# A change to a kernel

A Trainium2 kernel in raw Bass. Each change is traced through the code before it is run; then its result is given, and at the end why.

## The inputs

From the reference program:

~~~python
kernel_name = 'mk_adaln_ffn_d4_seqx_r8_fb1cd3'
~~~

The reference program's inputs, by name, type and shape:

~~~text
x: float32 [4, 256, 256]
fside_BxSxS_0: float32 [4, 256, 256]
cond_512: float32 [4, 64]
L0_cond_w: float32 [256]
L0_cond_u: float32 [256]
L0_ffn_w_gate: float32 [1024, 256]
L0_ffn_w_up: float32 [1024, 256]
L0_ffn_w_down: float32 [256, 1024]
L1_cond_w: float32 [256]
L1_cond_u: float32 [256]
L1_ffn_rw1: float32 [256, 128]
L1_ffn_rw2: float32 [128, 8]
L1_ffn_w1: float32 [8, 256, 1024]
L1_ffn_b1: float32 [8, 1024]
L1_ffn_w2: float32 [8, 1024, 256]
L1_ffn_b2: float32 [8, 256]
L2_cond_w: float32 [256]
L2_cond_u: float32 [256]
L2_ffn_wq_gate: int32 [704, 256]
L2_ffn_s_gate: float32 [704]
L2_ffn_wq_up: int32 [704, 256]
L2_ffn_s_up: float32 [704]
L2_ffn_wq_down: int32 [256, 704]
L2_ffn_s_down: float32 [256]
L3_cond_w: float32 [256]
L3_cond_u: float32 [256]
L3_ffn_ln_w: float32 [256]
L3_ffn_ln_b: float32 [256]
L3_ffn_W1: float32 [1024, 256]
L3_ffn_b1: float32 [1024]
L3_ffn_W2: float32 [256, 1024]
L3_ffn_b2: float32 [256]
~~~

## The kernel

This version passes the check below. Parts that the changes do not touch are left out, as marked.

~~~python
from contextlib import ExitStack
import concourse.bass as bass
from concourse import mybir
P = 128
ALU = mybir.AluOpType
ACT = mybir.ActivationFunctionType
F32 = mybir.dt.float32
F32R = mybir.dt.float32r
BF16 = mybir.dt.bfloat16
I32 = mybir.dt.int32
I16 = mybir.dt.int16
U32 = mybir.dt.uint32
AX = mybir.AxisListType
MAGIC = 1.5 * 2.0 ** 23
def bass_adaln_ffn_stack(nc: bass.Bass, A, out: bass.AP):
    B, S, C = A["x_bsc"].shape[0], 256, 256
    NT = B * S
    T = NT // P
    KC = C // P
# ... lines 20 to 22 left out
    E = A["moe_w1"].shape[0]
# ... lines 24 to 29 left out
    NB = C // 32
    RING = 3
    TILES = (2 * NT + E) // P + E
    with ExitStack() as ctx:
        def sb(name, shape, dt=F32):
            return ctx.enter_context(nc.sbuf_tensor(name, shape, dt))
        def sem(name):
            return ctx.enter_context(nc.semaphore(name))
        x = sb("x", [P, T, C])
        with nc.sbuf_tensor("y2r", [P, 2, 2, KC, 256], F32R) as y2r:
            pass
        v = sb("v", [P, KC, NT])
        with nc.sbuf_tensor("qgu", [P, 2, KC, HQ], F32R) as qgu:
            pass
        ek = sb("ek", [P, KC, NT])
        ekv = sb("ekv", [P, KC, NT])
        g = sb("g", [P, 2, KC, NT])
        y1 = sb("y1", [P, T, C])
        scr = sb("scr", [P, 7360])
        nf, nb, df, db, gv = (scr[:, i * NT:(i + 1) * NT] for i in range(5))
        decay = scr[:, 5 * NT:6 * NT + 1]
        template = scr[:, 6 * NT + 8:7 * NT + 9]
        ratio = sb("ratio", [P, 2, KC, NT])
        yT = sb("yT", [P, KC, NT])
# ... lines 54 to 59 left out
        identf = sb("identf", [P, P])
        identb = sb("identb", [P, P], BF16)
        pick = sb("pick", [P, P], BF16)
        onesf = sb("onesf", [P, P])
# ... lines 64 to 81 left out
        decay0 = [decay, big[:, 9216:9216 + NT + 1], decay, decay]
        silu0 = big[:, 15360:16384].rearrange("p (b n) -> p b n", b=2)
        W2_AT = KC * HI
        EW = W2_AT + IC * C
        hT = [yT[:, k].rearrange("p (c t) -> p c t", c=IC) for k in range(2)]
        W1_AT = RING * EW + NT
# ... lines 88 to 90 left out
        gcT = big[0:2 * E, RING * EW:RING * EW + NT]
        yr = [y1[:], g[:, 0].rearrange("p k (a c) -> p (k a) c", c=C)]
        qgu_i = scr[:, 0:3072].bitcast(I32).rearrange("p (m k h) -> p m k h", m=2, k=KC)
# ... lines 94 to 96 left out
        brf = scr[:, 5120:6400]
        lnb = scr[:, 6400:6656]
        br = scr[:, 6656:7296].bitcast(BF16)
        G = T // 2
# ... lines 101 to 127 left out
        wscale = small[:, 62:65]
        rw1 = sb("rw1", [P, KC, P])
        rw2 = sb("rw2", [P, E])
        cb = sb("cb", [2 * E, C])
        xg = sb("xg", [P, 3, C])
        ygT = sb("ygT", [P, 2, KC, P])
        nident = ygT[:, 0, 0]
        yo = sb("yo", [P, 2, C])
        squares0 = [xg[:, j // 2].bitcast(BF16)[:, (j % 2) * C:(j % 2 + 1) * C] for j in range(6)] + \
                   [yo[:, 0].bitcast(BF16)[:, j * C:(j + 1) * C] for j in range(2)]
# ... lines 138 to 144 stand in the diff
        mask = small[:, 320:448].rearrange("p (t k e) -> p t k e", t=T, k=2)
        nmask = small[:, 448:576].rearrange("p (t k e) -> p t k e", t=T, k=2)
        top = small[:, 576:592].rearrange("p (k t) -> p k t", k=2)
        idx = small[:, 592:608].rearrange("p (k t) -> p k t", k=2)
        act_e = small[:, 608:624].rearrange("p (k e) -> p k e", k=2)
        iota_e = small[:, 624:632]
        iota99 = small[:, 632:640]
        rmax = small[:, 640:648]
        rsum = small[:, 648:656]
        gc = small[:, 656:784].rearrange("p (t m e) -> p t m e", t=T, m=2)
        tmp64 = small[:, 784:848].rearrange("p (t e) -> p t e", t=T)
# ... lines 156 to 162 stand in the diff
        slot_of = sb("slot_of", [P, 3, 2 * T])
        in_slot = yT[:, 0].bitcast(BF16).rearrange("p (n q) -> p n q", n=2 * T)
        in_tile = yT[:, 1, 0:T * TILES].bitcast(BF16).rearrange("p (n j) -> p n j", n=2 * T)
# ... lines 166 to 171 stand in the diff
        tbase = small[:, 88:96]
        iota_t = sb("iota_t", [P, TILES])
        tcmp = sb("tcmp", [P, TILES, E])
        ex3 = small[:, 864:1120].rearrange("p (k n) -> p k n", k=4)
# ... lines 176 to 191 stand in the diff
            stat_sq stat_max stat_tok pow_ready scale_ready q_magic q_tr qT_ready gu_ready
            silu_ready z_ready sq2 amax2 rms2_in rms2_pow scale2 q2_magic q2_tr q2T_ready
            down_ready x_l0 sig1 yT_ready rh_ready rh_gelu logits lg_shift lg_exp masks_ready             gate_ready gcT_tr gcT_ready ps1_ready ps2_ready bias_ready l1_done             w3q w3t w3_copy l2_int xt2_tr sig2 y2_ready y2h_ready y2T_ready gu2_ready silu2_ready h2_ready down2 x_l2             r3_tr r3_copy sig3 y3_ready var3 pow3 hq3 hq3_tr hq3T u3_ready a3_ready g3_ready q3_ready
            q3_tr q3T_ready d3_ready ob_ready x_done stored w3_copy2 r3_copy2 bias_added br_ready b1_ready ld_b1 b1_turned b1s_ready w1_ready y1_stored a_ready b_ready rows_ps rows_ready ek_free zero_row""".split()
# ... lines 196 to 202 stand in the diff
            turns += [(p, c) for c in range(HC2)]
            if p == 0:
                turns += ["x1", "x2"]
            elif p + 2 < G:
                turns += [f"x{p + 2}"]
        bias_banks = (3, 4, 5, 7)
        def bank_of(turn):
            return ps[turns.index(turn) % 3]
        def freed(turn):
            n = turns.index(turn) - 3
# ... lines 213 to 216 left out
        def tile_cols(i):
            return slice(i * P, (i + 1) * P)
        def down_bank(i):
            return ps[4][:, 0:C] if i == T - 1 else ps[2][:, (i % 2) * C:(i % 2 + 1) * C]
# ... lines 221 to 224 left out
        def transpose_w3(pe, te):
            pe.wait_ge(s["w3q"], 2)
            for b in range(4):
                bank = ps[b][:].bitcast(BF16)
                for j in range(8):
                    if b < 2:
                        src = w3q[:, 0, j * C + b * P:j * C + (b + 1) * P]
# ... lines 232 to 237 left out
        def _(sp):
            sp.dma_start(cond[:], A["cond"].unsqueeze(0).to_broadcast([P, B, A["cond"].shape[1]])).then_inc(s["ld_small"], 16)
            sp.dma_start(wu[:], A["wu_cols"]).then_inc(s["ld_small"], 16)
            kT = A["kT"].rearrange("(k p) t -> p k t", p=P)
            sp.dma_start(v[:, 0], kT[:, 0]).then_inc(s["ld_v"], 16)
            sp.dma_start(v[:, 1], kT[:, 1]).then_inc(s["ld_v1"], 16)
            for m, n in enumerate(("gateT", "upT")):
                sp.dma_start(wgu[:, m], A[n].rearrange("(k p) h -> p k h", p=P)).then_inc(s["ld_wgu"], 16)
            sp.dma_start(wd, A["downT"].rearrange("(c p) n -> p c n", p=P)).then_inc(s["ld_wd"], 16)
            sp.dma_start(x[:], A["x_bsc"].rearrange("b (s p) c -> p (b s) c", p=P)).then_inc(s["ld_x"], 16)
            sp.dma_start(rw1[:], A["rw1"].rearrange("(k p) n -> p k n", p=P)).then_inc(s["ld_router"], 16)
            sp.dma_start(rw2[:], A["rw2"]).then_inc(s["ld_router"], 16)
            sp.dma_start(cb[E:2 * E, :], A["moe_b2"]).then_inc(s["ld_b2"], 16)
            sp.dma_start(sgu, A["s_gu"]).then_inc(s["ld_sgu"], 16)
            sp.wait_ge(s["zeroed"], 1)
            sp.dma_start(Y1[0:1, :], zeros[0:1, :]).then_inc(s["zero_row"], 16)
            sp.wait_ge(s["x_l0"], T)
            sp.dma_start(b1r, A["moe_b1"]).then_inc(s["ld_b1"], 16)
            for e in range(E):
                if e == RING:
                    sp.wait_ge(s["table_ready"], 1)
                if e >= RING:
                    last = sp.value_load(table[0:1, 2 * TILES + e - RING:2 * TILES + e - RING + 1], min_val=1, max_val=TILES)
                    sp.wait_ge(s["ps2_ready"], last)
                at = (e % RING) * EW
                sp.dma_start(big[:, at:at + W2_AT].rearrange("p (k i) -> p k i", k=KC),
                             A["moe_w1"][e].rearrange("(k p) i -> p k i", p=P)).then_inc(s["ld_w"], 16)
# ... lines 265 to 270 stand in the diff
                sp.dma_start(out_v[:, i], x[:, i]).then_inc(s["stored"], 16)
            sp.wait_ge(s["stored"], 16 * T)
        @block.gpsimd
        def _(pool):
            gp = nc.gpsimd
            steps = [0]
            def link(ins):
                steps[0] += 1
                ins.then_inc(s["pool_step"], 1)
                pool.wait_ge(s["pool_step"], steps[0])
            gp.memset(zeros[:], 0.0).then_inc(s["zeroed"], 1)
            gp.memset(tri[:], 1.0)
            gp.memset(reset, 1.0)
            gp.memset(identf[:], 0.0)
            gp.memset(nident, 0.0)
            gp.memset(onesf[:], 1.0)
            gp.memset(magic[:, 0:1], MAGIC)
            gp.memset(magic[:, 1:2], -MAGIC)
            gp.memset(pexp, -0.5)
            for w in (decay0[0], decay0[1], template):
                gp.memset(w[:, 0:NT + 1:S], 0.0)
            link(gp.iota(cand[:, 0, :].bitcast(I32), pattern=[[1, E]], base=0, channel_multiplier=0))
            gp.tensor_copy(iota_e, cand[:, 0, :].bitcast(I32))
            link(gp.iota(crow_i[:].bitcast(I32), pattern=[[0, 1]], base=0, channel_multiplier=1))
            gp.tensor_copy(iota_p[:, 0:1], crow_i[:].bitcast(I32))
            link(gp.iota(rowi[:, 0:1].bitcast(I32), pattern=[[0, 1]], base=1, channel_multiplier=1))
# ... lines 297 to 303 stand in the diff
            gp.affine_select(out=tri[:], in_=tri[:], compare_op=ALU.is_gt, fill=0.0, base=0,
                             pattern=[[1, P]], channel_multiplier=-1)
            gp.memset(reset.rearrange("p (e t) -> p e t", t=T)[:, :, 0:1], 0.0).then_inc(s["iota_done"], 1)
            link(gp.affine_select(out=identf[:], in_=identf[:], compare_op=ALU.not_equal, fill=1.0, base=0,
                                  pattern=[[-1, P]], channel_multiplier=1))
            gp.affine_select(out=nident, in_=nident, compare_op=ALU.not_equal, fill=-1.0, base=0,
                             pattern=[[-1, P]], channel_multiplier=1)
            gp.tensor_copy(identb[:], identf[:]).then_inc(s["consts"], 1)
            def power(i, src_sem, n, dst, src, dst_sem):
                pool.wait_ge(src_sem, n)
                gp.tensor_tensor(dst, src, pexp[:, 0:dst.shape[1]], ALU.pow).then_inc(dst_sem, 1)
            power(0, s["stat_tok"], 1, r_, ss, s["pow_ready"])
            for q in range(T // 2):
                power(q, s["rms2_in"], q + 1, r_[:, 2 * q:2 * q + 2], ss[:, 2 * q:2 * q + 2], s["rms2_pow"])
            for b in range(T // 2):
                pool.wait_ge(s["y1_ready"], b + 1)
                gp.dma_start(Y1[1 + 2 * b * P:1 + (2 * b + 2) * P, :].rearrange("(t p) c -> p t c", p=P),
                             y1[:, 2 * b:2 * b + 2]).then_inc(s["y1_stored"], 16)
# ... lines 322 to 356 stand in the diff
        def _(act):
            sc = nc.scalar
            steps = [0]
            def link(ins):
                steps[0] += 1
                ins.then_inc(s["act_step"], 1)
                act.wait_ge(s["act_step"], steps[0])
            act.wait_ge(s["ld_small"], 32)
            link(sc.activation(ew[:], wu[:, 0], ACT.Exp))
            link(sc.activation(ew[:], ew[:], ACT.Exp, scale=-1.0))
# ... lines 367 to 486 left out
            for h in range(2):
                for k in range(KC):
                    act.wait_ge(s["y1_tr"], 2 * h + k + 1)
# ... lines 490 to 500 left out
            def copy_w1(j):
                at = act.value_load(table[0:1, j:j + 1], min_val=0, max_val=(RING - 1) * EW)
                landed = act.value_load(table[0:1, TILES + j:TILES + j + 1], min_val=32, max_val=32 * E)
                act.wait_ge(s["ld_w"], landed)
                if j >= 3:
                    act.wait_ge(s["ps1_ready"], 2 * (j - 3) + 2)
                elif j == 2:
                    act.wait_ge(s["y1_stored"], 16 * (T // 2))
                sc.activation(w1c[j % 3], big[:, bass.ds(at, W2_AT)], ACT.Copy).then_inc(s["w1_ready"], 1)
            act.wait_ge(s["table_ready"], 1)
# ... lines 511 to 513 left out
            def copy_xT(j):
                act.wait_ge(s["xt_ready"], j + 1)
                if j >= 2:
                    act.wait_ge(s["ps1_ready"], 2 * (j - 1))
                sc.activation(ygT[:, j % 2].rearrange("p k t -> p (k t)"), ps[0][:, 0:C], ACT.Copy).then_inc(s["xt_copy"], 1)
            def gelu_tile(j):
                if j >= 2:
                    act.wait_ge(s["ps2_ready"], j - 1)
                for c in range(IC):
                    if c % 4 == 0:
                        act.wait_ge(s["ps1_ready"], 2 * j + c // 4 + 1)
                    ins = sc.activation(hT[j % 2][:, c], ps[1 + 2 * (j % 2) + c // 4][:, (c % 4) * P:(c % 4 + 1) * P], ACT.Gelu,
                                        bias=b1s[:, c, j:j + 1])
                    if c % 4 == 3:
                        ins.then_inc(s["h1_ready"], 1)
            def store_yo(j):
                act.wait_ge(s["ps2_ready"], j + 1)
# ... lines 531 to 538 stand in the diff
            copy_w1(1)
            def load_w3():
                act.wait_ge(s["ek_free"], 1)
                act.dma_start(w3nat[0].rearrange("p (c k) -> p c k", c=HC3),
                              A["w3a"].rearrange("(p c) k -> p c k", c=HC3)).then_inc(s["ld_w3"], 16)
                act.dma_start(w3nat[1].rearrange("p (c k) -> p c k", c=KC),
                              A["w3b"].rearrange("(c p) k -> p c k", p=P)).then_inc(s["ld_w3"], 16)
            def load_l2():
                for m, n in enumerate(("q_gateT", "q_upT")):
                    act.dma_start(qgu_i[:, m], A[n].rearrange("(k p) h -> p k h", p=P)).then_inc(s["ld_l2"], 16)
                act.dma_start(qd.bitcast(I32), A["q_downT"].rearrange("(c p) n -> p c n", p=P)).then_inc(s["ld_l2"], 16)
            def load_rows():
                act.wait_ge(s["ratio_ready"], 4)
                for dst, n in ((sdrow, "s_down"), (lnw, "ln_w"), (lnb, "ln_b"), (brf[:, 0:H3], "b3a"), (brf[:, H3:H3 + C], "b3b")):
                    act.dma_start(dst, A[n].unsqueeze(0).to_broadcast([P, A[n].shape[0]])).then_inc(s["ld_l3rows"], 16)
            for j in range(TILES):
                if j == 15:
                    load_w3()
                elif j == 17:
                    load_rows()
                elif j == 18:
# ... lines 560 to 619 left out
            def copy_ob(i):
# ... lines 621 to 623 left out
                sc.activation(ob[i % 2], ps[7][:, 0:C], ACT.Copy).then_inc(s["ob_ready"], 1)
            act.wait_ge(s["ld_sgu"], 16)
# ... lines 626 to 628 left out
            for p in range(G + 2):
                if 1 <= p <= G:
                    sigmoid_l3(p - 1)
                if p >= 1 and p + 1 < G:
# ... lines 633 to 635 left out
                if p < G:
# ... lines 637 to 639 left out
                if p < G:
# ... lines 641 to 643 left out
                if p >= 1 and p + 1 < G:
                    head_y2(p + 1)
                if p < G:
# ... lines 647 to 651 left out
                if 1 <= p <= G:
# ... lines 653 to 657 left out
                if 1 <= p <= G:
# ... lines 659 to 661 left out
        def _(dve):
            ve = nc.vector
            steps = [0]
            def link(ins):
                steps[0] += 1
                ins.then_inc(s["dve_step"], 1)
                dve.wait_ge(s["dve_step"], steps[0])
# ... lines 669 to 671 left out
            dve.wait_ge(s["ld_small"], 32)
            link(ve.tensor_reduce(tf[:, 0], cond[:], AX.X, ALU.add))
            ve.tensor_scalar(tf[:, 0], tf[:, 0], -1.0, 80.0, ALU.mult, ALU.min).then_inc(s["tf_sum"], 1)
            dve.wait_ge(s["ld_v"], 16)
# ... lines 676 to 686 left out
            def sweep(n, of_den, back=None):
# ... lines 688 to 699 left out
                if not back:
                    ve.tensor_tensor_scan(fwd, decay0[n][:, 0:NT], src, 0.0, ALU.mult, ALU.add).then_inc(s["swept"], 1)
                if back is not False:
                    ve.tensor_tensor_scan(bwd[:, ::-1], decay0[n][:, NT:0:-1], src[:, ::-1], 0.0,
# ... lines 704 to 718 left out
            def newton(n):
# ... lines 720 to 722 left out
                link(ve.scalar_tensor_tensor(d, d, 2.0, r0[n], ALU.subtract, ALU.mult))
            def y0_of(n):
                d = dc[n]
                dve.wait_ge(s["num_ps"], n + 1)
                for h in range(2):
                    c = slice(h * 512, (h + 1) * 512)
# ... lines 729 to 734 left out
            def rt1_of(n, b, src):
                c = slice((n % KC) * P, (n % KC + 1) * P)
                return ve.scalar_tensor_tensor(rt1[:, 2 * b:2 * b + 2, c], dc[n % 2][:, b * 256:(b + 1) * 256].rearrange("p (t c) -> p t c", t=2),
                                               tf[:, 0, b:b + 1], src.rearrange("p (t c) -> p t c", t=2), ALU.mult, ALU.mult)
            def late_ratio(n):
# ... lines 740 to 742 left out
                ve.tensor_tensor_scan(df, decay[:, 0:NT], ek[:, k], 0.0, ALU.mult, ALU.add)
                ve.tensor_tensor_scan(db[:, ::-1], decay[:, NT:0:-1], ek[:, k, ::-1], 0.0, ALU.mult, ALU.add)
                ve.tensor_tensor_scan(num, decay[:, 0:NT], ekv[:, k], 0.0, ALU.mult, ALU.add)
                ve.tensor_tensor_scan(nb[:, ::-1], decay[:, NT:0:-1], ekv[:, k, ::-1], 0.0, ALU.mult, ALU.add)
                dve.wait_ge(s["euk_ready"], n + 1)
                link(ve.tensor_tensor(gk, gk, ek[:, k], ALU.subtract))
# ... lines 749 to 759 left out
                for b in range(B):
                    c = slice(b * S, (b + 1) * S)
                    ins = ve.scalar_tensor_tensor(num[:, c], df[:, c], tf[:, 3, b:b + 1], num[:, c], ALU.mult, ALU.mult)
                ins.then_inc(s["ratio_ready"], 1)
                dve.wait_ge(s["ratio_ready"], n - 3)
# ... lines 765 to 771 left out
            link(ve.tensor_scalar(wmean, ps[7][:, 0:3], 1.0 / (C * H0), 1e-5, ALU.mult, ALU.max))
# ... lines 773 to 785 left out
            for h in range(2):
                ve.tensor_reduce(amax[:, 4 * h:4 * h + 4], y0t[:, 4 * h:4 * h + 4], AX.X, ALU.max,
# ... lines 788 to 791 left out
            ve.tensor_scalar(ss, ss, 1.0 / C, 1e-6, ALU.mult, ALU.add).then_inc(s["stat_tok"], 1)
# ... lines 793 to 801 left out
            int8_scale(slice(0, T), 1)
# ... lines 803 to 805 left out
            def q0T_of(q):
                dve.wait_ge(s["q_tr"], q + 1)
                ve.tensor_scalar(q0T[:, :, q * 256:(q + 1) * 256],
                                 ps[4 + (q + 2) % 4][:].rearrange("p (k t) -> p k t", k=KC), MAGIC, None,
                                 ALU.subtract).then_inc(s["qT_ready"], 1)
# ... lines 811 to 818 left out
            def amax_z(i):
                dve.wait_ge(s["z_ready"], 2 * i + 2)
                ve.tensor_reduce(amax[:, i:i + 1], z[:, i % 4], AX.X, ALU.max,
# ... lines 822 to 836 left out
            link(ve.scalar_tensor_tensor(dc[0], dc[0], 2.0, r0[2], ALU.subtract, ALU.mult))
            dve.wait_ge(s["ld_x"], 16)
            for p in range(T // 2):
                a, b = 2 * p, 2 * p + 1
                c = slice(a, a + 2)
# ... lines 842 to 855 left out
                elif p == 2:
# ... lines 857 to 861 left out
                elif p <= 2:
# ... lines 863 to 869 left out
                elif p == 1:
# ... lines 871 to 878 left out
            for b in range(T // 2):
# ... lines 880 to 882 left out
                elif b == 2:
# ... lines 884 to 886 left out
                ve.tensor_tensor(yb, yb, rt1[:, 2 * b:2 * b + 2], ALU.mult).then_inc(s["y1_ready"], 1)
# ... lines 888 to 893 left out
            link(ve.tensor_reduce(rmax, l_ps, AX.X, ALU.max))
            ve.tensor_tensor(lg, l_ps, rmax.unsqueeze(2).to_broadcast([P, T, E]), ALU.subtract).then_inc(s["lg_shift"], 1)
            dve.wait_ge(s["lg_exp"], 1)
            link(ve.tensor_reduce(rsum, pr, AX.X, ALU.add))
# ... lines 898 to 901 left out
            for k in range(2):
                link(ve.tensor_reduce(top[:, k], pr, AX.X, ALU.max))
                link(ve.tensor_tensor(cand, pr, top[:, k].unsqueeze(2).to_broadcast([P, T, E]), ALU.is_equal))
                link(ve.scalar_tensor_tensor(cand, cand, -99.0, io_99, ALU.mult, ALU.add))
                link(ve.tensor_reduce(idx[:, k], cand, AX.X, ALU.min))
# ... lines 907 to 911 left out
            dve.wait_ge(s["cum_ready"], 1)
            cum_ps, tot_ps = ps[3][:, 0:T * E], ps[3][:, T * E:2 * T * E]
            link(ve.tensor_tensor_scan(incl, reset, tot_ps, 0.0, ALU.mult, ALU.add))
            link(ve.tensor_tensor(offs, incl, tot_ps, ALU.subtract))
            link(ve.tensor_tensor(offs, offs, cum_ps, ALU.add))
            link(ve.tensor_scalar(nti, incl.rearrange("p (e t) -> p e t", t=T)[:, :, T - 1], 1.0 / P, 0.5 + 1.0 / 512, ALU.mult, ALU.add))
            link(ve.tensor_scalar(nti, nti, MAGIC, MAGIC, ALU.add, ALU.subtract))
            link(ve.tensor_tensor_scan(tend, onesf[:, 0:E], nti, 0.0, ALU.mult, ALU.add))
            link(ve.tensor_tensor(tbase, tend, nti, ALU.subtract))
            link(ve.tensor_scalar(tbase, tbase, float(P), None, ALU.mult))
            link(ve.scalar_tensor_tensor(slot, offs, 1.0, tbase.unsqueeze(2).to_broadcast([P, E, T]), ALU.add, ALU.add))
# ... lines 923 to 929 stand in the diff
            ve.scalar_tensor_tensor(slot_of[:, 1], slot_of[:, 0], -float(P), flat, ALU.mult, ALU.add)
            link(ve.tensor_tensor(in_tile, iota_t[:].unsqueeze(1).to_broadcast([P, 2 * T, TILES]),
                                  slot_of[:, 0].unsqueeze(2).to_broadcast([P, 2 * T, TILES]), ALU.is_equal))
            ve.tensor_tensor(holds[:, :, 0], in_tile, iota_i[:].rearrange("p k t -> p (k t)").unsqueeze(2).to_broadcast([P, 2 * T, TILES]), ALU.mult)
            ve.tensor_scalar(holds[:, :, 1], in_tile, iota_p[:, 1:2], None, ALU.mult).then_inc(s["b_ready"], 1)
            for k in range(2):
                c = slice(k * T, (k + 1) * T)
                ve.tensor_tensor(in_slot[:, c], iota_r[:].unsqueeze(1).to_broadcast([P, T, P]),
                                 slot_of[:, 1, c].unsqueeze(2).to_broadcast([P, T, P]), ALU.is_equal).then_inc(s["a_ready"], 1)
            link(ve.tensor_tensor(tcmp[:], iota_t[:].unsqueeze(2).to_broadcast([P, TILES, E]),
                                  tend.unsqueeze(1).to_broadcast([P, TILES, E]), ALU.is_ge))
            link(ve.tensor_reduce(te_[:, 0], tcmp[:], AX.X, ALU.add))
            link(ve.tensor_scalar(te_[:, 0], te_[:, 0], float(E - 1), None, ALU.min))
            link(ve.tensor_scalar(te_[:, 1], te_[:, 0], float(RING), -float(RING), ALU.is_ge, ALU.mult))
            link(ve.tensor_scalar(te_[:, 2], te_[:, 0], 2.0 * RING, -float(RING), ALU.is_ge, ALU.mult))
            link(ve.tensor_tensor(te_[:, 1], te_[:, 1], te_[:, 2], ALU.add))
            link(ve.tensor_tensor(te_[:, 1], te_[:, 1], te_[:, 0], ALU.add))
            ve.tensor_scalar(table[:, 0:TILES], te_[:, 1], float(EW), None, ALU.mult)
            ve.tensor_scalar(table[:, TILES:2 * TILES], te_[:, 0], 32.0, 32.0, ALU.mult, ALU.add)
            ve.tensor_scalar(of_tile[:], te_[:, 0], iota_p[:, 0:1], None, ALU.is_equal)
            ve.tensor_copy(table[:, 2 * TILES:], tend).then_inc(s["table_ready"], 1)
# ... lines 951 to 960 stand in the diff
            link(ve.tensor_tensor(gate, gate, tmp64, ALU.add))
            link(ve.tensor_reduce(act_e, ps[7][:, 0:2 * T * E].rearrange("p (t k e) -> p k e t", t=T, k=2), AX.X, ALU.add))
            link(ve.tensor_scalar(act_e, act_e, 1.0, None, ALU.min))
            for k in range(2):
                link(ve.tensor_tensor(nmask[:, :, k], nmask[:, :, k], act_e[:, k].unsqueeze(1).to_broadcast([P, T, E]), ALU.mult))
                link(ve.tensor_tensor(nmask[:, :, k], nmask[:, :, k], top[:, k].unsqueeze(2).to_broadcast([P, T, E]), ALU.mult))
            link(ve.tensor_tensor(coef, nmask[:, :, 0], nmask[:, :, 1], ALU.add))
            ve.tensor_tensor(gate, gate, coef, ALU.add).then_inc(s["gate_ready"], 1)
            def block_scales(n=64, ex3=ex3):
                link(ve.tensor_scalar(ex3[:, 0, 0:n].bitcast(I32), ex3[:, 0, 0:n].bitcast(I32), 0x7F800000, None, ALU.bitwise_and))
# ... lines 971 to 975 left out
            dve.wait_ge(s["ld_w3"], 32)
            for m in range(2):
                w3v = w3nat[m].rearrange("p (n j) -> p n j", j=32)
                half = ex_w[m][:, 1].unsqueeze(2).to_broadcast([P, 64, 32])
                link(ve.tensor_reduce(ex_w[m][:, 0], w3v, AX.X, ALU.max, apply_absolute_value=True))
# ... lines 981 to 983 left out
                ve.tensor_tensor(w3q[:, m].rearrange("p (n j) -> p n j", j=32), w3v, half, ALU.subtract).then_inc(s["w3q"], 1)
            dve.wait_ge(s["ld_l2"], 48)
            dve.wait_ge(s["w3q"], 2)
            ve.tensor_scalar(qgu[:], qgu_i, 128.0, None, ALU.subtract)
            dve.wait_ge(s["ld_l3rows"], 16 * 5)
            ve.scalar_tensor_tensor(qd, qd.bitcast(I32), 128.0, sdrow.unsqueeze(1).to_broadcast([P, HC2, C]),
                                    ALU.subtract, ALU.mult).then_inc(s["l2_int"], 1)
            for b in range(2):
                dve.wait_ge(s["w3t"], b + 1)
                ve.tensor_copy(w3T[:, 0, b * 1024:(b + 1) * 1024], ps[b][:].bitcast(BF16)).then_inc(s["w3_copy"], 1)
            for b in range(2):
                dve.wait_ge(s["r3_tr"], b + 1)
                ve.tensor_copy(r3t[:, 2 * b:2 * b + 2].rearrange("p t c -> p (t c)"), ps[4 + b][:]).then_inc(s["r3_copy"], 1)
            dve.wait_ge(s["br_ready"], 1)
            ve.tensor_copy(b1t.rearrange("p (r i) -> p r i", r=HC3),
                           br[:, 0:H3].rearrange("p (i r) -> p r i", r=HC3)).then_inc(s["b1_ready"], 1)
            def pair(w, p):
                return w[:, 2 * p:2 * p + 2].rearrange("p t c -> p (t c)")
            def combine(p):
# ... lines 1003 to 1009 stand in the diff
            def scale_y2(p):
                dve.wait_ge(s["sig2"], p + 1)
                c = slice(256 * p, 256 * (p + 1))
                ve.tensor_tensor(yT[:, :, c], yT[:, :, c], ratio[:, 0, :, c], ALU.mult).then_inc(s["y2_ready"], 1)
            def rest_y2(p):
                dve.wait_ge(s["y2h_ready"], p + 1)
                c = slice(256 * p, 256 * (p + 1))
                if p >= 2:
                    dve.wait_ge(s["gu2_ready"], HC2 * (p - 1))
                ve.tensor_tensor(y2r[:, p % 2, 1], yT[:, :, c], y2r[:, p % 2, 0].bitcast(F32), ALU.subtract).then_inc(s["y2T_ready"], 1)
# ... lines 1020 to 1043 left out
            def norm_apply(p):
                for t in range(2):
                    ins = ve.scalar_tensor_tensor(xh[:, t], res[:, 2 * p + t], mv3[:, 2 * p + t, 0:1], lnw, ALU.subtract, ALU.mult)
# ... lines 1047 to 1051 left out
            def norm_scales(p):
                hb3 = hb.rearrange("p t (n j) -> p (t n) j", j=32)
                link(ve.tensor_reduce(ex3[:, 0, 0:16], hb3, AX.X, ALU.max, apply_absolute_value=True))
                link(block_scales(16))
            def norm_quant(p):
# ... lines 1057 to 1062 left out
                ve.tensor_tensor(hq[p % 2].rearrange("p t (n j) -> p (t n) j", j=32), xh3,
                                 ex3[:, 1, 0:16].unsqueeze(2).to_broadcast([P, 16, 32]), ALU.subtract).then_inc(s["hq3"], 1)
# ... lines 1065 to 1068 left out
            def gelu_scales(i):
                dve.wait_ge(s["g3_ready"], i + 1)
                top3 = ex3[:, 0, 0:32]
                link(ve.tensor_reduce(top3, gl3[i % 2].rearrange("p (r n q) -> p n r q", r=HC3, q=4), AX.XY, ALU.max, apply_absolute_value=True))
                link(ve.tensor_scalar(top3.bitcast(I32), top3.bitcast(I32), 0x7F800000, None, ALU.bitwise_and))
                link(ve.tensor_scalar(top3, top3, 2.0 ** -120, None, ALU.max))
                bits = top3.bitcast(I32).unsqueeze(2).to_broadcast(by_block)
                ve.tensor_scalar(inverse.bitcast(I16).rearrange("p (n q) -> p n q", q=4), bits, -1.0 / 65536, 260.0 * 128, ALU.mult, ALU.add)
                link(ve.tensor_scalar(unit.bitcast(I16).rearrange("p (n q) -> p n q", q=4), bits, 1.0 / 65536, -6.0 * 128, ALU.mult, ALU.add))
            def gelu_quant(i):
# ... lines 1079 to 1082 left out
                link(ve.tensor_scalar(t, t, MAGIC, MAGIC, ALU.add, ALU.subtract))
# ... lines 1084 to 1094 left out
            dve.wait_ge(s["ld_sgu"], 16)
# ... lines 1096 to 1098 left out
            for p in range(G + 2):
                if 1 <= p <= G:
                    add_l2(p - 1)
                if 3 <= p <= G:
                    finish_tile(2 * p - 5)
                if 1 <= p <= G:
                    norm_stats(p - 1)
                if p >= 1 and p + 1 < G:
                    scale_y2(p + 1)
                if p < G:
# ... lines 1109 to 1111 left out
                if 1 <= p <= G:
                    norm_apply(p - 1)
                if p < G:
                    gate_l2(p, 1)
                if 1 <= p <= G:
                    norm_scales(p - 1)
                if p < G:
                    gate_l2(p, 2)
                if p >= 1 and p + 1 < G:
                    rest_y2(p + 1)
                if 1 <= p <= G:
                    norm_quant(p - 1)
                if p < G:
                    gate_l2(p, 3)
                if 2 <= p <= G:
# ... lines 1127 to 1129 left out
                if p < G:
# ... lines 1131 to 1134 left out
                if 1 <= p <= G:
# ... lines 1136 to 1140 left out
                if p + 2 < G:
# ... lines 1142 to 1145 left out
        def _(pe):
            te = nc.tensor
            def add_up(bank, n, part, of_den, tiles):
# ... lines 1149 to 1151 left out
                if part == 0:
                    pe.wait_ge(s["ek_ready" if of_den else "ekv_ready"], k + 1)
                elif part == 1:
                    pe.wait_ge(s["euk_ready" if of_den else "gv0_ready"], n + 1)
                else:
                    pe.wait_ge(s["swept"], 4 * n + (part - 1) + (0 if of_den else 2))
                src, unit = ((minus, nident), (plus, identf[:]), (fwd, identf[:]), (bwd, identf[:]))[part]
                for i in tiles:
                    at = i - tiles[0]
                    ins = te.matmul(ps[bank + at // 4][:, (at % 4) * P:(at % 4 + 1) * P], src[:, tile_cols(i)], unit,
                                    start=(part == 0 and at % 4 == 0), stop=(part == 3 and at % 4 == 3))
                if part == 3:
                    ins.then_inc(s["den_ps" if of_den else "num_ps"], 1)
            def add_all(bank, n, of_den, tiles=tuple(range(T))):
                for part in range(4):
                    add_up(bank, n, part, of_den, tiles)
# ... lines 1168 to 1171 left out
            te.matmul(ps[7][:, 0:3], onesf[:], wsum, start=True, stop=True).then_inc(s["wabs_sum"], 1)
# ... lines 1173 to 1178 left out
            for part in range(3):
                add_up(2, 2, part, False, tuple(range(T)))
# ... lines 1181 to 1190 left out
            def turn_y0(q):
                for i in (2 * q, 2 * q + 1):
                    pe.wait_ge(s["q_magic"], i + 1)
                    for k in range(KC):
                        ins = te.transpose(ps[4 + (q + 2) % 4][:, k * 256 + (i % 2) * P:k * 256 + (i % 2 + 1) * P],
                                           y0t[:, i, k * P:(k + 1) * P], identf[:])
                ins.then_inc(s["q_tr"], 1)
            def turn(i):
                pe.wait_ge(s["q2_magic"], i + 1)
                for h in range(2):
                    if i >= 1:
                        pe.wait_ge(s["q2T_ready"], 2 * i - 1 + h)
                    for c in range(4):
                        ins = te.transpose(ps[h][:, c * P:(c + 1) * P], z[:, i % 4, (4 * h + c) * P:(4 * h + c + 1) * P], identf[:])
# ... lines 1205 to 1225 left out
            for p in range(1, T // 2):
# ... lines 1227 to 1233 left out
                elif p == 2:
# ... lines 1235 to 1258 left out
            def ratio_to_tokens(l, bank, dst_sem):
                for i in range(T):
                    for k in range(KC):
                        ins = te.transpose(ps[bank + i // 2][:, (i % 2) * C + k * P:(i % 2) * C + (k + 1) * P],
                                           ratio[:, l % 2, k, tile_cols(i)], identf[:])
# ... lines 1264 to 1266 left out
            for h in range(2):
                pe.wait_ge(s["y1_ready"], 2 * h + 2)
                for k in range(KC):
                    for i in range(4):
                        ins = te.transpose(ps[4 + 2 * h + k][:, i * P:(i + 1) * P], y1[:, 4 * h + i, k * P:(k + 1) * P], identf[:])
                    ins.then_inc(s["y1_tr"], 1)
# ... lines 1273 to 1283 left out
            te.matmul(ps[3][:, T * E:2 * T * E], onesf[:], msum, start=True, stop=True)
            te.matmul(ps[7][:, 0:2 * T * E], onesf[:], small[:, 320:448], start=True, stop=True).then_inc(s["cum_ready"], 1)
# ... lines 1286 to 1291 left out
            def turn_gates(h):
# ... lines 1293 to 1295 left out
                else:
                    pe.wait_ge(s["rows_ready"], 1)
                for i in range(4):
                    ins = te.transpose(ps[6][0:2 * E, i * P:(i + 1) * P], gc[:, 4 * h + i].rearrange("p m e -> p (m e)"), identf[:])
                ins.then_inc(s["gcT_tr"], 1)
            def x_transpose(j):
                pe.wait_ge(ld_xg[j % 3], 16 * (j // 3 + 1))
                if j >= 1:
                    pe.wait_ge(s["xt_copy"], j)
                for k in range(KC):
                    ins = te.transpose(ps[0][:, k * P:(k + 1) * P], xg[:, j % 3, k * P:(k + 1) * P], identf[:])
                ins.then_inc(s["xt_ready"], 1)
            def down_tile(j, at):
                pe.wait_ge(s["h1_ready"], 2 * j + 2)
                if j >= 2:
                    pe.wait_ge(s["yo_ready"], j - 1)
                for c in range(IC):
                    ins = te.matmul(ps[5 + 2 * (j % 2)][:, 0:C], hT[j % 2][:, c], big[:, bass.ds(at + (W2_AT + c * C), C)],
                                    start=(c == 0), stop=(c == IC - 1))
                ins.then_inc(s["ps2_ready"], 1)
            pe.wait_ge(s["table_ready"], 1)
# ... lines 1317 to 1322 left out
            for j in range(TILES):
                at = pe.value_load(table[0:1, j:j + 1], min_val=0, max_val=(RING - 1) * EW)
                pe.wait_ge(s["w1_ready"], j + 1)
                pe.wait_ge(s["xt_copy"], j + 1)
                if j >= 2:
                    pe.wait_ge(s["h1_ready"], 2 * (j - 1))
                for c in range(IC):
# ... lines 1330 to 1332 left out
                    if c % 4 == 3:
                        ins.then_inc(s["ps1_ready"], 1)
# ... lines 1335 to 1340 left out
                before = at
            down_tile(TILES - 1, before)
            transpose_w3(pe, te)
            pe.wait_ge(s["ratio_ready"], 4)
            pe.wait_ge(s["yo_ready"], TILES)
# ... lines 1346 to 1350 left out
            pe.wait_ge(s["ld_b2"], 16)
            pe.wait_ge(s["ld_cb"], 16)
            pe.wait_ge(s["gcT_ready"], 2)
            for i in range(T):
                ins = te.matmul(ps[bias_banks[i // 2]][:, (i % 2) * C:(i % 2 + 1) * C], gcT[:, tile_cols(i)], cb[:], start=True, stop=True)
                if i % 2:
                    ins.then_inc(s["bias_ready"], 1)
            def x_to_channels(p):
# ... lines 1359 to 1362 left out
                for k in range(KC):
                    for t in range(2):
                        ins = te.transpose(bank_of(f"x{p}")[:, k * 256 + t * P:k * 256 + (t + 1) * P],
                                           x[:, 2 * p + t, k * P:(k + 1) * P], identf[:])
                ins.then_inc(s["xt2_tr"], 1)
            def gate_up_l2(p, c):
# ... lines 1369 to 1372 left out
                for part in range(2):
                    if c == 0:
                        pe.wait_ge(s["y2T_ready" if part else "y2h_ready"], p + 1)
                    for m in range(2):
                        for k in range(KC):
                            ins = te.matmul(bank_of((p, c))[:, m * 256:(m + 1) * 256], qgu[:, m, k, c * P:(c + 1) * P],
                                            y2r[:, p % 2, part, k], start=(part == 0 and m == 0 and k == 0),
                                            stop=(part == 1 and m == 1 and k == KC - 1))
                ins.then_inc(s["gu2_ready"], 1)
            def down_l2(p, t):
# ... lines 1383 to 1385 left out
                for c in range(HC2):
                    ins = te.matmul(ps[3][:, t * C:(t + 1) * C], h2T[p % 2][:, c, t * P:(t + 1) * P], qd[:, c],
# ... lines 1388 to 1399 left out
            def up_l3(i):
                pe.wait_ge(s["hq3T"], i // 2 + 1)
                for h in range(2):
                    if i >= 1:
                        pe.wait_ge(s["a3_ready"], 2 * i - 1 + h)
                    elif h == 0:
# ... lines 1406 to 1409 left out
                    te.matmul(ps[4 + h][:], pick[:], b1t[:, h * 512:(h + 1) * 512], start=False, stop=True).then_inc(s["u3_ready"], 1)
# ... lines 1411 to 1419 left out
            def down_l3(i):
# ... lines 1421 to 1423 left out
                else:
                    pe.wait_ge(s["bias_added"], G)
                for c in range(HC3):
                    te.matmul(ps[7][:, 0:C], q3T[i % 2][:, c], w3T[:, 1, c * C:(c + 1) * C], start=(c == 0), stop=False)
                te.matmul(ps[7][:, 0:C], pick[:], br[:, H3:H3 + C], start=False, stop=True).then_inc(s["d3_ready"], 1)
            x_to_channels(0)
            pe.wait_ge(s["l2_int"], 1)
            for p in range(G + 2):
                if p >= 1 and p + 1 < G:
                    x_to_channels(p + 1)
                if p < G:
# ... lines 1435 to 1437 left out
                if p < G:
# ... lines 1439 to 1441 left out
                if p < G:
                    for c in range(2, HC2):
                        gate_up_l2(p, c)
                if 1 <= p <= G:
# ... lines 1446 to 1449 left out
                if p < G:
# ... lines 1451 to 1453 left out
                if 1 <= p <= G:
                    up_l3(2 * p - 1)
                if p < G:
# ... lines 1457 to 1459 left out
def kernel(**inputs):
# ... lines 1461 to 1464 left out
    B, S, C = a["x"].shape
# ... lines 1466 to 1470 left out
    arrays = {
        "x_bsc": a["x"],
        "xT": a["x"].reshape(B * S, C).T,
        "kT": a["fside_BxSxS_0"].reshape(B * S, C).T,
# ... lines 1475 to 1499 left out
    A = {n[3:]: nc.dram_tensor(n, w.shape, mybir.dt.from_np(w.dtype), kind="ExternalInput").ap()
         for n, w in arrays.items()}
    out = nc.dram_tensor("out_x", (B, S, C), F32, kind="ExternalOutput").ap()
# ... lines 1503 to 1505 left out
~~~

## The check

Each version is built for the chip and then run in the instruction-level simulator with its race detector on. The run must end, and the outputs must be finite and agree with the reference within bounds. A version can fail by a data race, a semaphore race, a deadlock, NaN or inf, wrong values, a read of memory that it has not written, or a refusal by the build. The simulator fills memory that was never written with NaN and refuses most reads of bytes that still belong to an earlier tile.

## Change 1, to the kernel above

~~~diff
--- before.py
+++ after.py
@@ -138,7 +138,7 @@
         zeros = sb("zeros", [P, C])
         tri = sb("tri", [P, P])
         Y1 = nc.dram_tensor("token_rows", (1 + NT, C), F32, kind="Internal").ap()
-        YG = nc.dram_tensor("slot_outputs", (TILES * P, C), F32, kind="Internal").ap()
+        YT = nc.dram_tensor("choice_rows", (1 + 2 * NT + E, C), F32, kind="Internal").ap()
         lg = small[:, 128:192].rearrange("p (t e) -> p t e", t=T)
         pr = small[:, 192:256].rearrange("p (t e) -> p t e", t=T)
         cand = small[:, 256:320].rearrange("p (t e) -> p t e", t=T)
@@ -156,7 +156,6 @@
         rt = sb("rt", [P, 6, T * E])
         msum, incl, offs, slot, reset, ctiles = (rt[:, i] for i in range(6))
         posf = small[:, 96:112].rearrange("p (k t) -> p k t", k=2)
-        posi = sb("posi", [P, 2, T], U32)
         iota_p = sb("iota_p", [P, 2])
         iota_r = sb("iota_r", [P, P], BF16)
         iota_i = sb("iota_i", [P, 2, T], BF16)
@@ -166,6 +165,8 @@
         holds = yT[:, 1, 256:256 + T * 2 * TILES].bitcast(BF16).rearrange("p (n m j) -> p n m j", n=2 * T, m=2)
         rowf = sb("rowf", [P, 2, TILES])
         rowi = sb("rowi", [P, TILES], U32)
+        rowo = sb("rowo", [P, TILES], U32)
+        row_c = sb("row_c", [P, 3, TILES])
         of_tile = sb("of_tile", [P, TILES])
         nti = small[:, 72:80]
         tend = small[:, 80:88]
@@ -176,16 +177,14 @@
         ex_w = [ex3, tcmp[:].rearrange("p t e -> p (t e)").rearrange("p (k n) -> p k n", k=3)]
         te_ = sb("te_", [P, 3, TILES])
         table = sb("table", [P, 2 * TILES + E], I32)
-        crow = sb("crow", [P, E])
-        crow_f = sb("crow_f", [P, 1])
         crow_i = sb("crow_i", [P, 1], U32)
         sgu = small[:, 848:860].rearrange("p (m c) -> p m c", m=2)
         st3 = small[:, 1120:1168].rearrange("p (t s) -> p t s", t=T)
         mv3 = small[:, 1168:1184].rearrange("p (t s) -> p t s", t=T)
         pexp = small[:, 1184:1192]
         hrT = db
-        NAMES = """zeroed ld_sgu ld_v ld_small ld_w ld_w3 ld_cb y1_ready y1_tr cum_ready pos_ready
-            table_ready crow_ready xt_ready xt_copy h1_ready ld_b2
+        NAMES = """zeroed ld_sgu ld_v ld_small ld_w ld_w3 ld_cb y1_ready y1_tr cum_ready
+            table_ready rowo_ready xt_ready xt_copy h1_ready ld_b2
             yo_ready ld_v1 ld_wgu ld_wd ld_x ld_router ld_l2 ld_l3rows consts iota_done
             act_step dve_step pool_step tf_sum tf_ready tf2_ready decay_ready sx_ready ek_raw ek_ready ekv_ready clamped euk_ready
             ratio_ready gv0_ready swept den_ps num_ps dc_ready n3_taken r0_ready num_used wabs wabs_sum wscale_ready w_ternary y0_ready
@@ -196,7 +195,7 @@
         s = {n: sem(n) for n in NAMES}
         ld_xg = [sem(f"ld_xg_{i}") for i in range(3)]
         yg_stored = [sem(f"yg_stored_{i}") for i in range(2)]
-        ld_yr = [sem(f"ld_yr_{i}") for i in range(T)]
+        ld_yr = [sem(f"ld_yr_{p}") for p in range(G)]
         block = ctx.enter_context(nc.Block())
         turns = ["x0"]
         for p in range(G):
@@ -265,6 +264,15 @@
                 sp.dma_start(big[:, at + W2_AT:at + EW].rearrange("p (c n) -> p c n", c=IC),
                              A["moe_w2"][e].rearrange("(c p) n -> p c n", p=P)).then_inc(s["ld_w"], 16)
                 sp.wait_ge(s["ld_w"], 32 * (e + 1))
+            for b in range(2):
+                sp.wait_ge(yg_stored[b], 16 * (TILES // 2))
+            sp.dma_start(cb[0:E, :], YT[1 + 2 * NT:1 + 2 * NT + E, :]).then_inc(s["ld_cb"], 16)
+            sp.wait_ge(s["ratio_ready"], 4)
+            sp.wait_ge(s["ps1_ready"], 2 * TILES)
+            for p in range(G):
+                for k in range(2):
+                    at = 1 + k * NT + 2 * p * P
+                    sp.dma_start(yr[k][:, 2 * p:2 * p + 2], YT[at:at + 2 * P, :].rearrange("(t p) c -> p t c", p=P)).then_inc(ld_yr[p], 16)
             out_v = out.rearrange("b (s p) c -> p (b s) c", p=P)
             for i in range(T):
                 sp.wait_ge(s["x_done"], i + 1)
@@ -297,7 +305,7 @@
             gp.tensor_copy(iota_p[:, 1:2], rowi[:, 0:1].bitcast(I32))
             link(gp.iota(xg[:, 0, 0:P].bitcast(I32), pattern=[[1, P]], base=0, channel_multiplier=0))
             gp.tensor_copy(iota_r[:], xg[:, 0, 0:P].bitcast(I32))
-            link(gp.iota(xg[:, 1, 0:2 * T].bitcast(I32), pattern=[[0, 2], [1, T]], base=0, channel_multiplier=0))
+            link(gp.iota(xg[:, 1, 0:2 * T].bitcast(I32), pattern=[[1, 2 * T]], base=0, channel_multiplier=0))
             gp.tensor_copy(iota_i[:], xg[:, 1, 0:2 * T].bitcast(I32).rearrange("p (k t) -> p k t", k=2))
             link(gp.iota(table[:, 0:TILES], pattern=[[1, TILES]], base=0, channel_multiplier=0))
             gp.tensor_copy(iota_t[:], table[:, 0:TILES])
@@ -322,35 +330,37 @@
             pool.wait_ge(s["y1_stored"], 16 * (T // 2))
             pool.wait_ge(s["zero_row"], 16)
             pool.wait_ge(s["rows_ready"], 1)
-            for j in range(TILES):
-                if j >= 3:
-                    pool.wait_ge(s["xt_ready"], j - 2)
-                gp.indirect_dma_start(out=xg[:, j % 3], out_offset=None, in_=Y1,
-                                      in_offset=bass.IndirectOffsetOnAxis(ap=rowi[:, j:j + 1], axis=0)).then_inc(ld_xg[j % 3], 16)
-            for j in range(3):
-                pool.wait_ge(ld_xg[j], 16 * (TILES // 3))
-            link(gp.memset(pick[:], 0.0))
-            for row in (0, 64, 96):
-                link(gp.memset(pick[row:row + 1, :], 1.0))
-            pool.wait_ge(s["ld_l3rows"], 16 * 5)
-            link(gp.tensor_copy(br, brf))
-            link(gp.tensor_tensor(brf[64:P], brf[64:P], br[64:P], ALU.subtract))
-            link(gp.tensor_copy(br[64:P], brf[64:P]))
-            link(gp.tensor_tensor(brf[96:P], brf[96:P], br[96:P], ALU.subtract))
-            gp.tensor_copy(br[96:P], brf[96:P]).then_inc(s["br_ready"], 1)
-            pool.wait_ge(s["br_ready"], 1)
-            for b in range(2):
-                pool.wait_ge(yg_stored[b], 16 * (TILES // 2))
-            pool.wait_ge(s["crow_ready"], 1)
-            pool.wait_ge(s["pos_ready"], 1)
-            pool.wait_ge(s["ratio_ready"], 4)
-            gp.indirect_dma_start(out=cb[0:E, :], out_offset=None, in_=YG,
-                                  in_offset=bass.IndirectOffsetOnAxis(ap=crow_i[0:E, :], axis=0)).then_inc(s["ld_cb"], 16)
-            for i in range(T):
-                for k in range(2):
-                    gp.indirect_dma_start(out=yr[k][:, i], out_offset=None, in_=YG,
-                                          in_offset=bass.IndirectOffsetOnAxis(ap=posi[:, k, i:i + 1], axis=0))\
-                      .then_inc(ld_yr[i], 16)
+            def bias_term(n):
+                if n == 0:
+                    link(gp.memset(pick[:], 0.0))
+                    for row in (0, 64, 96):
+                        link(gp.memset(pick[row:row + 1, :], 1.0))
+                    pool.wait_ge(s["ld_l3rows"], 16 * 5)
+                    link(gp.tensor_copy(br, brf))
+                elif n == 4:
+                    gp.tensor_copy(br[96:P], brf[96:P]).then_inc(s["br_ready"], 1)
+                elif n == 2:
+                    link(gp.tensor_copy(br[64:P], brf[64:P]))
+                else:
+                    part = slice(64, P) if n == 1 else slice(96, P)
+                    link(gp.tensor_tensor(brf[part], brf[part], br[part], ALU.subtract))
+            for j in range(TILES + 5):
+                if j < TILES:
+                    if j >= 3:
+                        pool.wait_ge(s["xt_ready"], j - 2)
+                    gp.indirect_dma_start(out=xg[:, j % 3], out_offset=None, in_=Y1,
+                                          in_offset=bass.IndirectOffsetOnAxis(ap=rowi[:, j:j + 1], axis=0)).then_inc(ld_xg[j % 3], 16)
+                if j == 5:
+                    pool.wait_ge(s["rowo_ready"], 1)
+                if j >= 5:
+                    pool.wait_ge(s["yo_ready"], j - 4)
+                    gp.indirect_dma_start(out=YT, out_offset=bass.IndirectOffsetOnAxis(ap=rowo[:, j - 5:j - 4], axis=0),
+                                          in_=yo[:, (j - 5) % 2], in_offset=None).then_inc(yg_stored[(j - 5) % 2], 16)
+                if TILES - 1 <= j < TILES + 4:
+                    if j == TILES - 1:
+                        for b in range(3):
+                            pool.wait_ge(ld_xg[b], 16 * (TILES // 3))
+                    bias_term(j - TILES + 1)
             for p in range(G):
                 power(p, s["var3"], p + 1, r_[:, 2 * p:2 * p + 2], ss[:, 2 * p:2 * p + 2], s["pow3"])
         @block.scalar
@@ -531,8 +541,6 @@
                 if j >= 2:
                     act.wait_ge(yg_stored[j % 2], 16 * (j // 2))
                 sc.activation(yo[:, j % 2], ps[5 + 2 * (j % 2)][:, 0:C], ACT.Copy).then_inc(s["yo_ready"], 1)
-                act.wait_ge(s["yo_ready"], j + 1)
-                act.dma_start(YG[j * P:(j + 1) * P, :], yo[:, j % 2]).then_inc(yg_stored[j % 2], 16)
             sc.preload_act_table(ACT.Gelu)
             act.wait_ge(s["b1s_ready"], 1)
             copy_xT(0)
@@ -923,7 +931,6 @@
             for k in range(2):
                 link(ve.tensor_tensor(tmp64, mask[:, :, k], slot.rearrange("p (e t) -> p t e", t=T), ALU.mult))
                 link(ve.tensor_reduce(posf[:, k], tmp64, AX.X, ALU.add))
-            ve.tensor_copy(posi[:], posf).then_inc(s["pos_ready"], 1)
             flat = posf.rearrange("p k t -> p (k t)")
             link(ve.tensor_scalar(slot_of[:, 0], flat, 1.0 / P, -0.5 + 1.0 / 256, ALU.mult, ALU.add))
             link(ve.tensor_scalar(slot_of[:, 0], slot_of[:, 0], MAGIC, MAGIC, ALU.add, ALU.subtract))
@@ -951,10 +958,13 @@
             dve.wait_ge(s["rows_ps"], 1)
             link(ve.tensor_copy(rowf[:, 0], ps[6][:, TILES:2 * TILES]))
             link(ve.scalar_tensor_tensor(rowf[:, 1], ps[6][:, 0:TILES], float(P), rowf[:, 0], ALU.mult, ALU.add))
-            ve.tensor_copy(rowi[:], rowf[:, 1]).then_inc(s["rows_ready"], 1)
-            link(ve.tensor_tensor(crow[:], tbase, identf[:, 0:E], ALU.mult))
-            link(ve.tensor_reduce(crow_f[:], crow[:], AX.X, ALU.add))
-            ve.tensor_copy(crow_i[:], crow_f[:]).then_inc(s["crow_ready"], 1)
+            link(ve.tensor_scalar(rowf[:, 0], rowf[:, 1], NT + 0.5, -float(NT), ALU.is_gt, ALU.mult))
+            ve.tensor_tensor(rowi[:], rowf[:, 0], rowf[:, 1], ALU.add).then_inc(s["rows_ready"], 1)
+            ve.tensor_copy(row_c[:, 0, 0:1], onesf[:, 0:1])
+            ve.tensor_tensor(row_c[:, 0, 1:TILES], te_[:, 0, 1:TILES], te_[:, 0, 0:TILES - 1], ALU.subtract)
+            link(ve.tensor_scalar(row_c[:, 1], te_[:, 0], 1.0 + 2 * NT, identf[:, 0:1], ALU.add, ALU.mult))
+            link(ve.tensor_tensor(row_c[:, 2], row_c[:, 0], row_c[:, 1], ALU.mult))
+            ve.tensor_tensor(rowo[:], row_c[:, 2], rowf[:, 1], ALU.add).then_inc(s["rowo_ready"], 1)
             gate, coef = gc[:, :, 1], gc[:, :, 0]
             ve.tensor_tensor(gate, mask[:, :, 0], top[:, 0].unsqueeze(2).to_broadcast([P, T, E]), ALU.mult)
             link(ve.tensor_tensor(tmp64, mask[:, :, 1], top[:, 1].unsqueeze(2).to_broadcast([P, T, E]), ALU.mult))
@@ -1003,7 +1013,7 @@
                 dve.wait_ge(s["bias_ready"], p + 1)
                 ve.tensor_tensor(pair(x, p), pair(x, p), ps[bias_banks[p]][:], ALU.add).then_inc(s["bias_added"], 1)
                 for i in (2 * p, 2 * p + 1):
-                    dve.wait_ge(ld_yr[i], 32)
+                    dve.wait_ge(ld_yr[p], 32)
                     dve.wait_ge(s["bias_added"], p + 1)
                     link(ve.scalar_tensor_tensor(x[:, i], yr[0][:, i], top[:, 0, i:i + 1], x[:, i], ALU.mult, ALU.add))
                     ve.scalar_tensor_tensor(x[:, i], yr[1][:, i], top[:, 1, i:i + 1], x[:, i], ALU.mult, ALU.add).then_inc(s["l1_done"], 1)
~~~

### Trace

1. Hunks in order.
- DRAM `YG` becomes `YT`, with 1 + 2·NT + E rows.
- `posi` is removed.
- SBUF `rowo` (U32) and `row_c` are new.
- `crow` and `crow_f` are removed.
- `pos_ready` and `crow_ready` go; `rowo_ready` is new.
- `ld_yr` shrinks from T to G semaphores.
- SP loads `cb[0:E]` and `yr[k]` from `YT`.
- The `iota_i` pattern becomes 0..2T−1.
- The Pool loop gains a scatter of `yo` into `YT` and interleaves `bias_term`; the tail gathers go.
- ACT's store of `yo` is removed.
- The DVE `posi` copy is removed.
- DVE computes `rowi` and `rowo`.
- `combine` waits on `ld_yr[p]`.

2. Sizes. `top` is 16 columns with k=2, so T=8, NT=1024, G=4. `iota_e` has 8 columns, so E=8. TILES = 2056//128 + 8 = 24. `YT` has 2057 rows, 0..2056.

3. Row numbers. `holds[:, :, 0]` now carries n = k·8 + t, from 0 to 15, exact in bf16. `holds[:, :, 1]` carries `iota_p[:, 1:2]` = partition + 1. The matmul that fills `ps[6]` is left out. The DVE lines then form `rowf[:, 1]` = 128·n + p + 1 = 1 + k·1024 + token for a filled slot, and 0 for an empty one.
- `rowi` subtracts 1024 where the value exceeds 1024.5. 1024 stays 1024, 1025 becomes 1, 2048 becomes 1024. All lie inside `Y1`'s 1025 rows.
- SP reads `at = 1 + k * NT + 2 * p * P`. For p=0, k=0 that is rows 1..256; for p=3, k=1 rows 1793..2048. `"(t p) c -> p t c"` puts row 1 + k·1024 + 128t + p at tile t, partition p, the inverse of `rowf[:, 1]`. Each token has one slot per choice, so rows 1..2048 are each written once.

4. Constant rows. `slot` = `offs` + 1.0 + `tbase`, so slot 0 of an expert's first tile is empty and gathers the zero row of `Y1`.
- `nti` rounds count/128 + 0.5 + 1/512. Count 0 gives 1, 127 gives 1, 128 gives 2, so every expert owns a tile and the sum stays within 24.
- `te_[:, 0]` therefore steps by 0 or 1. `row_c[:, 0]` is 1 on an expert's first tile, column 0 included through `onesf`.
- `row_c[:, 1]` is 2049 + e on partition 0 and zero elsewhere. `rowo` at that slot is 2049..2056, matching `YT[1 + 2 * NT:1 + 2 * NT + E, :]`.
- Spare tiles clamp to `float(E - 1)`; their difference is 0, so row 2056 is written once.

5. Same-engine order of the new DVE lines. The two writes of `row_c[:, 0]` carry no semaphore, but the next instruction is a `link` and the reader follows that wait. The Trainium skill, "VectorE: DVE Perf Modes", counts one intervening DVE op as removing a stale same-engine read. `te_[:, 0]` and `rowf` come from earlier links. The fp32 to U32 outputs hold integers below 2^24. `ps[6]` is last read before `rows_ready`, as `turn_gates` needs.

6. Deadlock in the merged Pool loop? Trip j issues gather j after `xt_ready` ≥ j−2, then scatter j−5 after `yo_ready` ≥ j−4.
- ACT's `store_yo(m)` waits `yg_stored[m % 2]` ≥ 16·(m//2), which is scatter m−2, issued at trip m+3. That trip needs `xt_ready` ≥ m+1 and `yo_ready` ≥ m−1, both met before tile m is stored.
- Trip 7: gather 7 needs `xt_ready` 5, scatter 2 needs `yo_ready` 3, which needs scatter 0 from trip 5.
- Gather j sits behind the store of tile j−6, which depends only on gathers up to a few tiles ahead. The order within the PE and ACT loops is partly left out.
- Trip 23 waits `ld_xg[b]` ≥ 128 (8 gathers each), then `ld_l3rows` ≥ 80. ACT issues `load_rows` at j == 17, behind `ratio_ready` ≥ 4. By then scatters 0..18 are issued, so ACT's stores up to tile 20 are free and tile 17 is reachable. `late_ratio` is on DVE, whose call sites are left out; `rowo_ready` is raised ahead of the gate lines.
- Trips 24..27 run `bias_term` 1..4 in the old order; trip 28 issues scatter 23. Each `yg_stored` ends at 12·16 = 192, the value SP waits for. No cycle appears.

7. SP's new loads. The waits for 192 cover all 24 scatters, so the `YT` reads follow the writes. `yr[1]` lies in `g`, guarded by `ratio_ready` ≥ 4. `yr[0]` is `y1`, guarded by `ps1_ready` ≥ 2·TILES. The removed `br_ready` wait on Pool guarded nothing these loads touch.

8. `ld_yr[p]` receives two DMAs and only the full 32 is awaited. `combine(p)` reads tiles 2p and 2p+1 of both `yr`, exactly what the two DMAs fill. No partial count is used.

9. Order between scatters. Empty slots have `rowo` = 0, so they write row 0 of `YT`.
- There are 3072 slots, of which 2048 carry tokens and 8 carry constants, leaving 1016 empty. At least 8 tiles write row 0, each from many partitions.
- Within one DMA the index repeats. The Trainium skill, "DMA: Bandwidth & Descriptors", requires unique destination indices in a scatter; a repeated row keeps one writer's data. Row 0 is never read, so values are unharmed.
- Across DMAs: scatter m waits `yo_ready` ≥ m+1. ACT's store m waited for scatter m−2, and store m−1 for scatter m−3. So m is ordered after every scatter up to m−2. Nothing orders it after m−1: that one increments the other `yg_stored`, and Pool never waits on either. The same page states that two DMAs on one queue are not ordered in their writes and that only the completion semaphore orders them.
- Do two neighbouring tiles both write row 0? An expert's last tile has empty slots unless its count is 127 modulo 128. Eight experts use about 16 + 4 tiles, at most 23 or 24. The sum of ceil((c+1)/128) for balanced counts near 256 is 16 to 24, commonly about 20, leaving spare tiles 20..23 wholly empty. With two spare tiles, or one spare after expert 7's last tile, scatters 22 and 23 both write row 0. Skewed routing gives the same: small experts take one mostly empty tile each, side by side.
- Both `out=YT` patterns also name the whole tensor.
That is an unordered write pair to the same DRAM bytes.

10. Space and legality. `rowo` and `row_c` add 384 bytes per partition, less the removed tensors. Semaphores drop by five. Indirect DMA is on GpSimd, with U32 indices in SBUF like `rowi`. Row 0 receives finite data, since empty slots gather the zero row.

11. Weighing. Indices, counts and waits are consistent, and the output values would be right. The fault found is the dump row: neighbouring scatters write `YT[0]` with no semaphore between them, which the slot arithmetic makes very likely for any routing, and indices repeat inside single scatters. A refusal of repeated indices would arise only at run time. A pass would need the detector to overlook write-after-write between indirect DMAs of one queue. The forecast is a data race on `YT`.

Verdict before the run: it fails with a data race (chance of passing: 42 in 100).

### Result

The version failed with a data race.

~~~text
RaceCondition: Single-core race (core 0)
WRITE(choice_rows) without proper synchronization with prior op WRITE(choice_rows) that updates yg_stored_0 to 16, but this WRITE only waited on yg_stored_0 >= 0. Both are SDMA packets (numbered per (queue, engine) ring, over the whole run, in the order their producers registered them): prior is packets on SWDGE queue 0 (qPoolDynamic) engines 1,2,3,4,5,6,7,8,9,10,11,12,13,14,15 (#10 on engine 0); current is packets on SWDGE queue 0 (qPoolDynamic) engines 0,1,2,3,4,5,6,7,8,9,10,11,12,13,14,15 (#12 on engine 0): the two DMAs spray these bytes over their engines differently (or the simulator does [cut]
Prior Instruction I-261 :  PL DMACopy out=[dt.float32@choice_rows_set:[[256, 2057], [1, 256]]] in=[dt.float32@yo_set:[[512, 128], [1, 256]], dt.uint32@rowo_set:[[24, 128], [1, 1]], R[Pool_last_index_259]] queue=qPoolDynamic mode=Copy oob_is_err=True cce_op=AluOpType.bypass single_packet=False ant_dge_precooked=False  update:S[yg_stored_0]+=16
Current Instruction I-269 :  PL DMACopy out=[dt.float32@choice_rows_set:[[256, 2057], [1, 256]]] in=[dt.float32@yo_set+256:[[512, 128], [1, 256]], dt.uint32@rowo_set+1:[[24, 128], [1, 1]], R[Pool_last_index_267]] queue=qPoolDynamic mode=Copy oob_is_err=True cce_op=AluOpType.bypass single_packet=False ant_dge_precooked=False  update:S[yg_stored_1]+=16
~~~

## Trying a fix

Step 9 found it: I-261 is scatter 0 (`rowo` column 0, raising `yg_stored_0` to 16), I-269 scatter 1 (`rowo+1`), whose observed wait on that semaphore is 0. The message is cut. Each scatter must first wait for its predecessor's full count, on Pool.

~~~diff
--- before.py
+++ after.py
@@ -355,4 +355,6 @@
                 if j >= 5:
                     pool.wait_ge(s["yo_ready"], j - 4)
+                    if j >= 6:
+                        pool.wait_ge(yg_stored[j % 2], 16 * (j // 2 - 2))
                     gp.indirect_dma_start(out=YT, out_offset=bass.IndirectOffsetOnAxis(ap=rowo[:, j - 5:j - 4], axis=0),
                                           in_=yo[:, (j - 5) % 2], in_offset=None).then_inc(yg_stored[(j - 5) % 2], 16)
~~~

Scatter j-5 now waits for scatter j-6: trip 6 asks `yg_stored[0]` for 16, trip 28 for 192, its twelfth increment. The awaited DMA is already issued, so no new cycle arises, and later increments of that semaphore follow the wait. This holds whether the detector compares rows or the whole pattern of `YT`. Remaining risks are repeated row 0 inside one scatter and a hidden fault in SP's loads; both look smaller than the cure. Chance of passing: 83 in 100.

The patched version failed with a data race.

~~~text
RaceCondition: Serialization hazard (Pool instruction with Q7 core 4 reading SBUF partitions 64-79 then Pool instruction with Q7 core 0 reading SBUF partitions 64-79): the earlier instruction completes at semaphore $242 >= 160 and engine Pool has only waited for $242 >= 144 when the current instruction issues; two Q7 cores both reading, or both writing, the same 16 SBUF partitions at the same time can corrupt data and hang the Pool engine (seen on trn2 hardware). Make the Pool engine wait for the earlier instruction's completion before it issues the current one.
Earlier instruction:
[cut]
~~~

### A second try, on top of the first

The first race is gone; one that it hid now shows. The message is cut before naming instructions. Counts 144 and 160 fit `yg_stored[1]` at trip 24: the added wait was for scatter 17 (144) in trip 23, scatter 19 completes at 160. Scatter 19 reads `rowo` from partition 0, so core 4 takes partitions 64-79; `bias_term(1)` starts its operands at 64, so core 0 takes them. The interleaving set this off; trips 25 and 26 repeat it for 96 and 64 as start. Each term needs its trip's scatter complete. Conversely, the unlinked `br[96:P]` copy at trip 27 precedes scatter 23, which reads those partitions with other cores: the removed `br_ready` wait guarded that, contrary to step 7. Both waits belong beside the terms.

~~~diff
--- before.py
+++ after.py
@@ -340,4 +340,5 @@
                 elif n == 4:
                     gp.tensor_copy(br[96:P], brf[96:P]).then_inc(s["br_ready"], 1)
+                    pool.wait_ge(s["br_ready"], 1)
                 elif n == 2:
                     link(gp.tensor_copy(br[64:P], brf[64:P]))
@@ -363,4 +364,5 @@
                         for b in range(3):
                             pool.wait_ge(ld_xg[b], 16 * (TILES // 3))
+                    pool.wait_ge(yg_stored[(j - 5) % 2], 16 * ((j - 3) // 2))
                     bias_term(j - TILES + 1)
             for p in range(G):
~~~

Trip 24 now waits for 160 on `yg_stored[1]`, trip 27 for 192 on `yg_stored[0]`: each is the count of a scatter already issued, so no cycle forms. Gathers are complete by trip 23, and terms 0 to 3 end in linked steps, term 4 now in the `br_ready` wait, so neither order of core assignments overlaps. A hidden fault in SP's loads or in the values remains possible but less likely. Chance of passing: 86 in 100.

The patched version passed the check.

The run confirms that the patch cures both faults for the check; it was not run on a chip. The two waits of the last try were not tested apart. Each scatter now follows the one before it, and overlap between bias terms and scatters is given up; at trip 23 term 0 needs no such wait, so "Each term needs its trip's scatter complete" is too wide.

"for 96 and 64 as start" is reversed: trip 25 starts at 64, trip 26 at 96. "contrary to step 7" is false: step 7 spoke only of SP's loads, and before the change that wait protected the tail gathers. The first try's "must" with "on Pool" names one choice: as far as the printed part of its loop shows, ACT could instead wait before raising `yo_ready`.

## Why change 1 failed

The Trainium skill, "DMA: Bandwidth & Descriptors", decides the first race: a shared queue does not order two DMAs' writes, a wait on the first one's completion semaphore does. Before the change, ACT's stores went to disjoint blocks `YG[j * P:(j + 1) * P, :]`, so no order was needed. The runs do not settle whether the detector compares indexed rows or the whole pattern: scatters 0 and 1 both write row 0 only if expert 0 has fewer than 127 choices.

The second fault has another rule. In a Pool compute instruction the Q7 cores are counted from the operand's start partition, so operands that start at 0 and at 64 give the same partitions to different cores, and Pool has to wait for completion between them where both read or both write those partitions. Before the change, the `ld_xg` waits closed all the gathers before the bias lines, and the `br_ready` wait closed those lines before the next gathers.

Repeated row-0 indices inside one scatter remain. SP reads only rows 1..2056, each written once, so by the code a chip's outputs would likely be unharmed by the unordered row-0 writes (not run).

On a chip. Only the checker objects to the unordered row-0 writes; by the code and the pages no harm to the result on a chip follows from them (not run).

The trace in hindsight. Step 9 decided the first race. Its example, "scatters 22 and 23 both write row 0", was a guess about routing; the reported pair is scatters 0 and 1, with no spare tile involved.

Step 9's "each from many partitions" is false: an expert with count 126 modulo 128 leaves one empty slot in its last tile. Its range "16 to 24" should start at 17: eight counts of at most 255 sum to at most 2040, below 2048. Step 4's tile count is sound, and the counts 2057, 24, 192, 128 and 1016 recount correctly.

The second fault was in view and missed. Step 6 checked the interleaved `bias_term` calls for deadlock alone, and step 7 weighed the removed `br_ready` wait against SP's loads alone. Neither compared start partitions with the scatters' index reads. Step 11's "Indices, counts and waits are consistent" is therefore false of the waits. Its "very likely for any routing" is too wide as well: with 256 choices for each expert, only tiles 2, 5, ..., 23 have empty slots, and no two of them are neighbours.

Steps 3, 6 and 7 rested on left-out lines (the `ps[6]` matmul, loop order, the readers of `y1`). Step 11's doubts are settled for the simulator: the detector does compare indirect DMAs of one queue, and repeated indices were not refused in the patched version.

To carry over. When stores to disjoint DRAM blocks become indirect scatters into one tensor with a shared dump row, check that each scatter is ordered, directly or through another engine, after the completion of every earlier scatter that can write the same row. Waits for slot reuse on two alternating semaphores order a scatter only after the one two back. When Pool work is interleaved with those scatters, also compare start partitions and wait between instructions in which different cores both read or both write the same partitions.
